# Start-up order of the macaron kernel: the fourth tile's load, first norm and first feed-forward half moved earlier, with the attention-bias preparation

A Trainium2 kernel in Tile, reviewed for correctness before it was run.

## The reference

~~~python
import numpy as np
import jax
import jax.numpy as jnp
def _softmax(x, axis=-1):
    return jax.nn.softmax(x, axis=axis)
def _gelu(x):
    return jax.nn.gelu(x, approximate=True)
def _silu(x):
    return jax.nn.silu(x)
def _sigmoid(x):
    return jax.nn.sigmoid(x)
def _layernorm(x, axis=-1, eps=1e-05):
    m = jnp.mean(x, axis=axis, keepdims=True)
    v = jnp.var(x, axis=axis, keepdims=True)
    return (x - m) / jnp.sqrt(v + eps)
def _scatter_add(tgt, idx, src, axis=0):
    return tgt.at[idx].add(src)
def _segment_sum(src, seg, n):
    return jax.ops.segment_sum(src, seg, n)
kernel_name = 'mk_macaron_d1_jaxref_r2_50e679'
def setup_inputs(seed: int=0):
    np.random.seed(seed)
    _w = jnp.asarray
    def _L0_attn_setup():
        import jax, jax.numpy as jnp
        import numpy as np
        DIM = 512
        HEADS = 16
        HEAD_DIM = DIM // HEADS
        K = 13
        NS = K // 2
        SCALE = HEAD_DIM ** (-0.5)
        key = jax.random.key(seed)
        ks = jax.random.split(key, 5)
        B, L = (2, 2048)
        x = jax.random.normal(ks[0], (B, L, DIM), jnp.float32)
        qkv_w = jax.random.normal(ks[1], (3 * DIM, DIM), jnp.float32) * 0.02
        qkv_b = jnp.zeros((3 * DIM,), jnp.float32)
        rpb = jax.random.normal(ks[2], (HEADS, 2 * K - 1), jnp.float32) * 0.02
        proj_w = jax.random.normal(ks[3], (DIM, DIM), jnp.float32) * 0.02
        proj_b = jnp.zeros((DIM,), jnp.float32)
        return dict(x=x, qkv_w=qkv_w, qkv_b=qkv_b, rpb=rpb, proj_w=proj_w, proj_b=proj_b)
    _L0_attn_in = _L0_attn_setup()
    def _L0_ffn_setup():
        import jax, jax.numpy as jnp
        import numpy as np
        BLOCK_SIZE = 32
        FP6_E2M3_MAX = 7.5
        def _build_fp6_e2m3_grid():
            vals = set()
            for bits in range(64):
                s = bits >> 5 & 1
                e = bits >> 3 & 3
                m = bits & 7
                v = m / 8.0 if e == 0 else (1.0 + m / 8.0) * 2.0 ** (e - 1)
                vals.add(-v if s else v)
            return np.array(sorted(vals), dtype=np.float32)
        _GRID = jnp.asarray(_build_fp6_e2m3_grid())
        def _nearest_on_grid(x, grid):
            idx = jnp.clip(jnp.searchsorted(grid, x), 0, grid.shape[0] - 1)
            idx_lo = jnp.maximum(idx - 1, 0)
            v_hi = grid[idx]
            v_lo = grid[idx_lo]
            return jnp.where(jnp.abs(x - v_lo) <= jnp.abs(x - v_hi), v_lo, v_hi)
        def _mx_quantize(t, eps=1e-30):
            rows, K = t.shape
            blocks = t.reshape(rows, K // BLOCK_SIZE, BLOCK_SIZE)
            scales = jnp.maximum(jnp.max(jnp.abs(blocks), axis=-1) / FP6_E2M3_MAX, eps)
            q = _nearest_on_grid(blocks / scales[..., None], _GRID)
            return (q, scales)
        key = jax.random.key(seed)
        k1, k2, k3 = jax.random.split(key, 3)
        x = jax.random.normal(k1, (8, 4096, 512), dtype=jnp.float32)
        weight = jax.random.normal(k2, (512, 512), dtype=jnp.float32) * 0.02
        bias = jax.random.normal(k3, (512,), dtype=jnp.float32) * 0.02
        return {'x': x, 'weight': weight, 'bias': bias}
    _L0_ffn_in = _L0_ffn_setup()
    _d = {'L0_attn_x': _L0_attn_in['x'], 'L0_attn_qkv_w': _L0_attn_in['qkv_w'], 'L0_attn_qkv_b': _L0_attn_in['qkv_b'], 'L0_attn_rpb': _L0_attn_in['rpb'], 'L0_attn_proj_w': _L0_attn_in['proj_w'], 'L0_attn_proj_b': _L0_attn_in['proj_b'], 'L0_ffn_weight': _L0_ffn_in['weight'], 'L0_ffn_bias': _L0_ffn_in['bias']}
    _x0 = _d['L0_attn_x']
    _d['L0_attn_x'] = jax.random.normal(jax.random.fold_in(jax.random.key(seed), 1), (4, 4096, 512), dtype=_x0.dtype)
    del _x0
    return _d
def reference(L0_attn_x, L0_attn_qkv_w, L0_attn_qkv_b, L0_attn_rpb, L0_attn_proj_w, L0_attn_proj_b, L0_ffn_weight, L0_ffn_bias):
    def _L0_attn_ref(x, qkv_w, qkv_b, rpb, proj_w, proj_b):
        import jax, jax.numpy as jnp
        import numpy as np
        DIM = 512
        HEADS = 16
        HEAD_DIM = DIM // HEADS
        K = 13
        NS = K // 2
        SCALE = HEAD_DIM ** (-0.5)
        B, L, C = x.shape
        qkv = (x @ qkv_w.T + qkv_b).reshape(B, L, 3, HEADS, HEAD_DIM).transpose(2, 0, 3, 1, 4)
        q, k, v = (qkv[0] * SCALE, qkv[1], qkv[2])
        i = jnp.arange(L)
        ni = jnp.clip(i - NS, 0, L - K)
        pi = NS + jnp.where(i < NS, NS - i, 0) + jnp.where(i + NS >= L, L - i - 1 - NS, 0)
        j = jnp.arange(K)
        nbr = ni[:, None] + j[None, :]
        bidx = pi[:, None] + j[None, :]
        kg = k[:, :, nbr, :]
        vg = v[:, :, nbr, :]
        attn = jnp.einsum('bhld,bhlkd->bhlk', q, kg) + rpb[:, bidx][None]
        attn = jax.nn.softmax(attn, axis=-1)
        out = jnp.einsum('bhlk,bhlkd->bhld', attn, vg)
        out = out.transpose(0, 2, 1, 3).reshape(B, L, C)
        return out @ proj_w.T + proj_b
    def _L0_ffn_ref(x, weight, bias):
        import jax, jax.numpy as jnp
        import numpy as np
        BLOCK_SIZE = 32
        FP6_E2M3_MAX = 7.5
        def _build_fp6_e2m3_grid():
            vals = set()
            for bits in range(64):
                s = bits >> 5 & 1
                e = bits >> 3 & 3
                m = bits & 7
                v = m / 8.0 if e == 0 else (1.0 + m / 8.0) * 2.0 ** (e - 1)
                vals.add(-v if s else v)
            return np.array(sorted(vals), dtype=np.float32)
        _GRID = jnp.asarray(_build_fp6_e2m3_grid())
        def _nearest_on_grid(x, grid):
            idx = jnp.clip(jnp.searchsorted(grid, x), 0, grid.shape[0] - 1)
            idx_lo = jnp.maximum(idx - 1, 0)
            v_hi = grid[idx]
            v_lo = grid[idx_lo]
            return jnp.where(jnp.abs(x - v_lo) <= jnp.abs(x - v_hi), v_lo, v_hi)
        def _mx_quantize(t, eps=1e-30):
            rows, K = t.shape
            blocks = t.reshape(rows, K // BLOCK_SIZE, BLOCK_SIZE)
            scales = jnp.maximum(jnp.max(jnp.abs(blocks), axis=-1) / FP6_E2M3_MAX, eps)
            q = _nearest_on_grid(blocks / scales[..., None], _GRID)
            return (q, scales)
        batch_shape = x.shape[:-1]
        in_features = x.shape[-1]
        x2 = x.astype(jnp.float32).reshape(-1, in_features)
        w2 = weight.astype(jnp.float32)
        xq, xs = _mx_quantize(x2)
        wq, ws = _mx_quantize(w2)
        xd = (xq * xs[..., None]).reshape(x2.shape)
        wd = (wq * ws[..., None]).reshape(w2.shape)
        out = xd @ wd.T + bias
        return out.reshape(*batch_shape, -1)
    x = L0_attn_x
    x = x + 0.5 * _L0_ffn_ref(_layernorm(x, axis=-1), L0_ffn_weight, L0_ffn_bias)
    x = x + _L0_attn_ref(_layernorm(x, axis=-1), L0_attn_qkv_w, L0_attn_qkv_b, L0_attn_rpb, L0_attn_proj_w, L0_attn_proj_b)
    x = x + 0.5 * _L0_ffn_ref(_layernorm(x, axis=-1), L0_ffn_weight, L0_ffn_bias)
    return x
_drawn_inputs = setup_inputs
def setup_inputs(seed=0):
    import zlib
    import numpy as np
    out = dict(_drawn_inputs(seed))
    spreads = {'L0_attn_qkv_b': (0.0, 0.1), 'L0_attn_proj_b': (0.0, 0.1)}
    factors = {'L0_attn_rpb': 48.072, 'L0_ffn_bias': 3.017}
    for name, (base, spread) in spreads.items():
        noise = np.random.default_rng([zlib.crc32(name.encode()), seed]).standard_normal(out[name].shape)
        drawn = base * np.exp(spread * noise) if base else spread * noise
        out[name] = jnp.asarray(drawn.astype(out[name].dtype))
    for name, factor in factors.items():
        out[name] = (out[name] * factor).astype(out[name].dtype)
    return out
~~~

## The kernel before

This version passed the check below.

~~~python
from contextlib import ExitStack
import concourse.bass as bass
import concourse.tile as tile
from concourse import mybir
from concourse.masks import make_identity
from concourse._compat import with_exitstack
F32 = mybir.dt.float32
F16 = mybir.dt.float16
BF16 = mybir.dt.bfloat16
I32 = mybir.dt.int32
F8 = mybir.dt.float8e4
AF = mybir.ActivationFunctionType
ALU = mybir.AluOpType
AX = mybir.AxisListType
PSUM = bass.MemoryType.PSUM
DRAM = bass.MemoryType.DRAM
P = 128
HEADS = 16
NK = 13
NS = NK // 2
QN = 30
KN = QN + NK - 1
QR = 32
KV = 3 * KN
GROUP = 4
GT = GROUP * P
MAXB = 18
PSB = 6
RING = 8 * P
QB = 32
Q_MAX = 7.5
Q_EPS = 1e-30
LN_EPS = 1e-5
F8_SCALE = 64.0
BELOW_ONE = 1.0 - 2.0 ** -24
MASKED = -1e38
XS = 4.0
PS = 1024.0
QO, KO, VO, PO, FO = 0, 512, 1024, 1536, 2048
@with_exitstack
def macaron_kernel(
    ctx: ExitStack,
    tc: tile.TileContext,
    x: bass.AP,
    qkv_w: bass.AP,
    qkv_b: bass.AP,
    rpb: bass.AP,
    proj_w: bass.AP,
    proj_b: bass.AP,
    ffn_w: bass.AP,
    ffn_b: bass.AP,
    out: bass.AP,
):
    nc = tc.nc
    n_batch, length, dim = x.shape
    xf = x.rearrange("b l c -> (b l) c")
    of = out.rearrange("b l c -> (b l) c")
    KC = dim // P
    D = dim // HEADS
    NB = dim // QB
    NREL = 2 * NK - 1
    NT = n_batch * length // P
    NG = length // GT
    QSCALE = D ** -0.5
    assert D == QB == 32 and KC == 4 and rpb.shape == (HEADS, NREL) and length % GT == 0
    const = ctx.enter_context(tc.tile_pool(name="const", bufs=1))
    dram = ctx.enter_context(tc.tile_pool(name="dram", bufs=2, space=DRAM))
    ps_m = ctx.enter_context(tc.tile_pool(name="ps_m", bufs=3, space=PSUM))
    ps_s = ctx.enter_context(tc.tile_pool(name="ps_s", bufs=1, space=PSUM))
    ps_v = ctx.enter_context(tc.tile_pool(name="ps_v", bufs=1, space=PSUM))
    xp = ctx.enter_context(tc.tile_pool(name="xp", bufs=23))
    yp = ctx.enter_context(tc.tile_pool(name="yp", bufs=1))
    sm = ctx.enter_context(tc.tile_pool(name="sm", bufs=2))
    q8p = ctx.enter_context(tc.tile_pool(name="q8p", bufs=1))
    hlp = ctx.enter_context(tc.tile_pool(name="hlp", bufs=1))
    xtp = ctx.enter_context(tc.tile_pool(name="xtp", bufs=3))
    x2p = ctx.enter_context(tc.tile_pool(name="x2p", bufs=2))
    vtp = ctx.enter_context(tc.tile_pool(name="vtp", bufs=2))
    ident = const.tile([P, P], F32, name="ident")
    make_identity(nc, ident)
    nudge = const.tile([P, 1], F32, name="nudge")
    nc.gpsimd.memset(nudge, -(2.0 ** -28) * (1 + 2.0 ** -10))
    least = const.tile([P, 2 * NB], F32, name="least")
    nc.vector.memset(least, F8_SCALE * XS * Q_EPS)
    p_scale = const.tile([P, MAXB], F32, name="p_scale")
    nc.vector.memset(p_scale, PS)
    minus_half = const.tile([P, 2], F32, name="minus_half")
    nc.gpsimd.memset(minus_half, -0.5)
    wt = const.tile([P, 2, KC, 5 * dim], F16, name="wt")
    half_ffn_b = const.tile([P, dim], F32, name="half_ffn_b")
    after_b = const.tile([P, dim], F32, name="after_b")
    qk_b = const.tile([P, 2, KC], F32, name="qk_b")
    coef = const.tile([P, 4], F32, name="coef")
    cf, cp, alpha = coef[:, 0:1], coef[:, 1:2], coef[:, 2:3]
    table = const.tile([P, 3, KC, KN], F32, name="table")
    halo = const.tile([P, KC, 2, 2, KN], F16, name="halo")
    def bc(t, n):
        return t.unsqueeze(2).to_broadcast([t.shape[0], t.shape[1], n])
    def blocks(t):
        return t.rearrange("p (n q) -> p n q", q=QB)
    def tie_to_lower(t):
        nc.vector.scalar_tensor_tensor(t, t, BELOW_ONE, t, ALU.mult, ALU.min)
        ti = t.bitcast(I32)
        nc.vector.tensor_scalar(ti, ti, 1, None, ALU.bitwise_or)
    def product(pm, lhs, rhs):
        n = 0
        for a, b in ((0, 1), (1, 0), (0, 0)):
            for c in range(KC):
                nc.tensor.matmul(
                    pm, lhs(a, c), rhs(b, c), start=(n == 0), stop=(n == 3 * KC - 1)
                )
                n += 1
    slots = {}
    def begin(slot, stage, rank=5):
        slots.setdefault(slot, []).append((rank, stage))
    def run_slot(slot):
        for _, stage in sorted(slots.pop(slot, ()), key=lambda e: e[0]):
            for n, rank in stage:
                begin(slot + n, stage, rank)
                break
    xs, ys = {}, {}
    def load(t):
        xs[t] = xp.tile([P, dim], F32, tag="x", name=f"x{t}")
        nc.sync.dma_start(out=xs[t], in_=xf[t * P : (t + 1) * P, :])
    def statistics(t, which, mv):
        st = sm.tile([P, 6], F32, tag=f"st{which}", name=f"st{which}_{t}")
        nc.vector.bn_stats(st, xs[t])
        nc.vector.bn_aggr(mv, st)
    def factors(t, which, mv, n=1):
        rs = sm.tile([P, n], F32, tag=f"rs{which}{n}", name=f"rs{which}_{t}")
        nc.gpsimd.tensor_scalar(
            rs, mv[:, :n, 1], XS ** -2, LN_EPS * XS ** -2, ALU.mult, ALU.add
        )
        nc.gpsimd.tensor_tensor(rs, rs, minus_half[:, :n], ALU.pow)
        nb = sm.tile([P, n], F32, tag=f"nb{which}{n}", name=f"nb{which}_{t}")
        if n == 1:
            nc.gpsimd.tensor_scalar(nb, mv[:, 0, 0:1], rs, -1.0, ALU.mult, ALU.mult)
        else:
            nc.gpsimd.tensor_tensor(nb, mv[:, :n, 0], rs, ALU.mult)
            nc.gpsimd.tensor_scalar(nb, nb, -1.0, None, ALU.mult)
        return rs, nb
    def high(y, hl):
        nc.scalar.copy(hl[:, :, 0, :], y)
    def low(y, hl, dst):
        nc.vector.tensor_tensor(hl[:, :, 1, :], y, hl[:, :, 0, :], ALU.subtract)
        nc.sync.dma_start_transpose(out=dst, in_=hl.rearrange("p u s k -> p (u s k)"))
    held = []
    together = {}
    def enlist(slot, t, which):
        together.setdefault(slot, ([], []))[0].append((t, which))
    def moments(slot, t, which):
        tiles, mv = together[slot]
        if not mv:
            mv.append(sm.tile([P, 2, 2], F32, tag="mv", bufs=4, name=f"mv{slot}"))
        statistics(t, which, mv[0][:, tiles.index((t, which)), :])
    def quantised_norms(slot):
        tiles, mv = together.pop(slot)
        n = len(tiles)
        rs, nb = factors(slot, "q", mv[0], n)
        yield 1, 1
        spare = tiles[0][0] >= NT - GROUP - 1
        if spare:
            y = xp.tile([P, dim], F32, tag="x", name=f"yq{slot}").unsqueeze(1)
        else:
            y = yp.tile([P, 2, dim], F32, tag="yq", bufs=2, name=f"yq{slot}")[:, :n]
        for u, (t, _) in enumerate(tiles):
            nc.scalar.activation(
                y[:, u], xs[t], AF.Identity, bias=nb[:, u : u + 1], scale=rs[:, u : u + 1]
            )
        yield 1, 1
        yb = y.rearrange("p u (n q) -> p (u n) q", q=QB)
        sc = sm.tile([P, 2 * NB], F32, tag="sc", bufs=4, name=f"sc{slot}")[:, : n * NB]
        nc.vector.tensor_reduce(sc, yb, AX.X, ALU.max, apply_absolute_value=True)
        nc.vector.scalar_tensor_tensor(
            sc, sc, F8_SCALE / Q_MAX, least[:, : n * NB], ALU.mult, ALU.max
        )
        r = sm.tile([P, 2 * NB], F32, tag="r", bufs=4, name=f"r{slot}")[:, : n * NB]
        nc.vector.reciprocal(r, sc)
        yield 1, 1
        mult = nc.vector if spare else nc.gpsimd
        mult.tensor_tensor(yb, yb, bc(r, QB), ALU.mult)
        yield 1, 1
        q8 = q8p.tile([P, 2, dim], F8, tag="q8", name=f"q8_{slot}")[:, :n]
        nc.scalar.activation(q8, y, AF.Identity, bias=nudge, saturate=False)
        yield 1, 3
        mult.tensor_tensor(
            yb, q8.rearrange("p u (n q) -> p (u n) q", q=QB), bc(sc, QB), ALU.mult
        )
        yield 1, 3
        if spare:
            hl = xp.tile([P, dim], F32, tag="x", name=f"hlq{slot}").bitcast(F16)
            hl = hl.rearrange("p (u s k) -> p u s k", u=1, s=2)
        else:
            hl = hlp.tile([P, 2, 2, dim], F16, tag="hlq", name=f"hlq{slot}")[:, :n]
        high(y, hl)
        yield 1, 1
        t0 = tiles[0][0]
        is_held = t0 in HELD and tiles[0][1] == "n3"
        if is_held and t0 >= NT - 13:
            g, i = divmod(t0 - (NT - 13), GROUP)
            if i == 0:
                held.append(x2p.tile([P, 2, KC, GROUP, P], F16, tag="x2", name=f"held{g}"))
            xT = held[g][:, :, :, i, :].unsqueeze(1)
        elif is_held:
            xT = xp.tile([P, dim], F32, tag="x", name=f"xT{slot}").bitcast(F16)
            xT = xT.rearrange("p (u s c q) -> p u s c q", u=1, s=2, c=KC)
        else:
            xT = xtp.tile([P, 2, 2, KC, P], F16, tag="xT", name=f"xT{slot}")
        low(y, hl, xT[:, :n].rearrange("p u s c q -> p (u s c) q"))
        for u, (t, _) in enumerate(tiles):
            ys[t] = xT[:, u]
    def ffn(t, which):
        xT = ys.pop(t)
        pm = ps_m.tile([P, dim], F32, tag="mm", name=f"pm{which}_{t}")
        product(
            pm, lambda s, c: xT[:, s, c, :], lambda s, c: wt[:, s, c, FO : FO + dim]
        )
        yield 1, 8
        nc.vector.scalar_tensor_tensor(xs[t], pm, cf, xs[t], ALU.mult, ALU.add)
    def first_half(t):
        yield from ffn(t, "f1")
        yield 1, 2
        mv = sm.tile([P, 1, 2], F32, tag="mvn2", name=f"mvn2_{t}")
        statistics(t, "n2", mv[:, 0, :])
        yield 1, 2
        rs, nb = factors(t, "n2", mv)
        yield 1, 2
        y = yp.tile([P, 1, dim], F32, tag="yn2", bufs=1, name=f"yn2_{t}")
        nc.scalar.activation(y[:, 0], xs[t], AF.Identity, bias=nb, scale=rs)
        hl = hlp.tile([P, 1, 2, dim], F16, tag="hln2", name=f"hln2_{t}")
        high(y, hl)
        yield 2, 2
        g, i = divmod(t, GROUP)
        if i == 0:
            x2[g] = x2p.tile([P, 2, KC, GROUP, P], F16, tag="x2", name=f"x2_{g}")
        low(y, hl, x2[g][:, :, :, i, :].rearrange("p s c q -> p (s c) q"))
    x2 = {}
    v_dram = {}
    def values(t):
        g, i = divmod(t, GROUP)
        b, in_batch = divmod(t * P, length)
        if in_batch == 0:
            v_dram[b] = dram.tile([2, length, dim], F16, tag="vd", name=f"vd{b}")
        xg = x2[g]
        pm = ps_m.tile([P, dim], F32, tag="mm", name=f"pmv_{t}")
        product(pm, lambda s, c: xg[:, s, c, i, :], lambda s, c: wt[:, s, c, VO : VO + dim])
        yield 1, 7
        vt = vtp.tile([P, 2, dim], F16, tag="vt", name=f"vt{t}")
        nc.scalar.copy(vt[:, 0, :], pm)
        nc.vector.tensor_tensor(vt[:, 1, :], pm, vt[:, 0, :], ALU.subtract)
        nc.sync.dma_start(
            out=v_dram[b][:, in_batch : in_batch + P, :].rearrange("s l c -> l s c"), in_=vt
        )
    n_blocks = -(-length // QN)
    def span(j):
        q0 = min(j * QN, length - QN)
        return q0, min(max(q0 - NS, 0), length - KN)
    def kind(j):
        return 1 if j == 0 else 2 if j == n_blocks - 1 else 0
    def late(j):
        return QR - QN if j == n_blocks - 1 else 0
    group_blocks = []
    done = 0
    for g in range(NG):
        first = done
        while done < n_blocks and span(done)[1] + KN <= (g + 1) * GT:
            done += 1
        assert done - first <= MAXB
        group_blocks.append((first, done))
    assert done == n_blocks
    n_items = n_batch * NG * KC
    qk, probs, stacks = {}, {}, {}
    def item_of(m):
        g, c = divmod(m, KC)
        return g // NG, g % NG, c
    def project_qk(m):
        b, g, c = item_of(m)
        xg = x2[b * NG + g]
        t = qkp.tile([P, 2, 2, KN + GT], F16, tag="qk", name=f"qk{m}")
        qk[m] = t
        pms = []
        def project(s):
            pm = ps_m.tile([P, GT], F32, tag="mm", name=f"pmqk{s}_{m}")
            pms.append(pm)
            o = (QO, KO)[s] + c * P
            product(
                pm,
                lambda a, kc: wt[:, a, kc, o : o + P],
                lambda a, kc: xg[:, a, kc].rearrange("p i q -> p (i q)"),
            )
        def put_high(s):
            bias = qk_b[:, s, c : c + 1]
            nc.scalar.activation(t[:, s, 0, KN:], pms[s], AF.Identity, bias=bias)
        def put_low(s):
            bias = qk_b[:, s, c : c + 1]
            nc.vector.scalar_tensor_tensor(
                t[:, s, 1, KN:], pms[s], bias, t[:, s, 0, KN:], ALU.add, ALU.subtract
            )
        project(0)
        yield 1, 5
        project(1)
        put_high(0)
        if g > 0:
            nc.scalar.copy(t[:, :, :, :KN], halo[:, c])
        yield 1, -1
        put_low(0)
        put_high(1)
        if c == KC - 1:
            del x2[b * NG + g]
        yield 1, 0
        put_low(1)
        yield 2, 8
        if g + 1 < NG:
            nc.scalar.copy(halo[:, c], t[:, :, :, GT:])
    def load_stack(b, g, pair):
        j0, j1 = group_blocks[g]
        st = vsp.tile([P, MAXB, 2 * P], F16, tag="vs", name=f"vs{b}_{g}_{pair}")
        stacks[b, g, pair] = st
        vd = v_dram[b]
        runs = []
        for j in range(j0, j1):
            k0 = span(j)[1]
            if runs and k0 == runs[-1][1] + runs[-1][2] * QN:
                runs[-1][2] += 1
            else:
                runs.append([j - j0, k0, 1])
        for r, s in enumerate((0, 0, 1)):
            if r == 2:
                yield STEP, 9
            for i, k0, n in runs:
                nc.sync.dma_start(
                    out=st[r * KN : (r + 1) * KN, i : i + n, :],
                    in_=bass.AP(
                        vd.tensor, vd.offset + (s * length + k0) * dim + pair * 2 * P,
                        [[dim, KN], [QN * dim, n], [1, 2 * P]],
                    ),
                )
    def softmax(m):
        b, g, c = item_of(m)
        j0, j1 = group_blocks[g]
        n = j1 - j0
        t = qk.pop(m)
        ps = ps_s.tile([P, 3, 2, 256], F32, tag="s", name=f"ps{m}")
        for i in range(n):
            q0, k0 = (KN + at - g * GT for at in span(j0 + i))
            q0 -= late(j0 + i)
            u, w = divmod(i, PSB)
            for part, sides in ((0, 2), (1, 1)):
                for h in range(4):
                    rows = slice(h * D, (h + 1) * D)
                    nc.tensor.matmul(
                        ps[rows, u, :sides, w * KN : (w + 1) * KN],
                        t[rows, 0, part, q0 : q0 + QR], t[rows, 1, :sides, k0 : k0 + KN],
                        start=part == 0, stop=part == 1,
                    )
        def pieces(i, e):
            while i < e:
                u, w = divmod(i, PSB)
                whole = max((e - i) // PSB, 1) if w == 0 else 1
                f = min(e, (u + whole) * PSB)
                yield slice(u, u + whole), slice(w, w + (f - i) // whole)
                i = f
        yield 1, 9
        sf = sfp.tile([P, MAXB, KN], F32, tag="sf", name=f"sf{m}")
        s4 = sf.rearrange("p (u w) k -> p u w k", w=PSB)
        p4 = ps[:, :, :, : PSB * KN].rearrange("p u a (w k) -> p a u w k", k=KN)
        first = 1 if kind(j0) == 1 else 0
        last = n - (1 if kind(j1 - 1) == 2 else 0)
        for i, e in ((0, first), (first, last), (last, n)):
            for u, w in pieces(i, e):
                o = s4[:, u, w, :]
                bias = table[:, kind(j0 + i), c, :].unsqueeze(1).unsqueeze(1).to_broadcast(o.shape)
                nc.vector.tensor_tensor(o, p4[:, 0, u, w, :], bias, ALU.add)
        for u, w in pieces(0, n):
            o = s4[:, u, w, :]
            nc.vector.tensor_tensor(o, o, p4[:, 1, u, w, :], ALU.add)
        yield 1, 2
        s = sf[:, :n, :]
        top = sm.tile([P, MAXB], F32, tag="top", name=f"top{m}")
        nc.vector.tensor_reduce(top[:, :n], s, AX.X, ALU.max)
        yield 1, 4
        nc.gpsimd.tensor_tensor(s, s, bc(top[:, :n], KN), ALU.subtract)
        yield 1, 9
        nc.scalar.activation(s, s, AF.Exp, scale=alpha)
        yield 1, 4
        total = sm.tile([P, MAXB], F32, tag="total", name=f"total{m}")
        nc.vector.tensor_reduce(total[:, :n], s, AX.X, ALU.add)
        nc.vector.reciprocal(total[:, :n], total[:, :n])
        nc.vector.tensor_tensor(total[:, :n], total[:, :n], p_scale[:, :n], ALU.mult)
        yield 1, 4
        nc.gpsimd.tensor_tensor(s, s, bc(total[:, :n], KN), ALU.mult)
        yield 2, 8
        p = p_tile
        ph = p[:, :n, :KN]
        nc.scalar.copy(ph, s)
        nc.scalar.copy(p[:, :n, 2 * KN : KV], ph)
        yield 2, 4
        nc.gpsimd.tensor_tensor(p[:, :n, KN : 2 * KN], s, ph, ALU.subtract)
        pT = ptp.tile([P, MAXB, P], F16, tag="pT", name=f"pT{m}")
        nc.sync.dma_start_transpose(out=pT[:, :n, :], in_=p[:, :n, :].rearrange("p n k -> p (n k)"))
        probs[m] = pT
    def attend(m):
        b, g, c = item_of(m)
        j0, j1 = group_blocks[g]
        n = j1 - j0
        pT = probs.pop(m)
        st = stacks[b, g, c // 2]
        col = (c % 2) * P
        per = n if n * QN <= 512 else -(-n // 2)
        pv = ps_v.tile([P, 2, 512], F32, tag="v", name=f"pv{m}")
        for i in range(n):
            u, w = divmod(i, per)
            r = late(j0 + i)
            for h in range(4):
                nc.tensor.matmul(
                    pv[h * D : (h + 1) * D, u, w * QN : (w + 1) * QN],
                    st[:KV, i, col + h * D : col + (h + 1) * D],
                    pT[:KV, i, h * QR + r : h * QR + r + QN],
                    start=True, stop=True,
                )
        runs = []
        for i in range(n):
            u, w = divmod(i, per)
            q0 = b * length + (j0 + i) * QN
            skip = b * length + span(j0 + i)[0]
            skip = q0 - skip
            at, q, e = w * QN + skip, q0, QN - skip
            while e:
                k = min(e, (q // RING + 1) * RING - q)
                r = runs[-1] if runs else None
                if r and r[0] == u and r[1] + r[3] == at and q % RING:
                    r[3] += k
                else:
                    runs.append([u, at, q, k])
                at, q, e = at + k, q + k, e - k
        if c % 2 == 1:
            del stacks[b, g, c // 2]
        yield 1, 0
        for u, at, q, k in runs:
            r = q % RING
            nc.scalar.activation(
                ring[:, 0, c, r : r + k], pv[:, u, at : at + k], AF.Copy, scale=1.0 / PS
            )
        yield 1, 0
        for u, at, q, k in runs:
            r = q % RING
            nc.vector.scalar_tensor_tensor(
                ring[:, 1, c, r : r + k], pv[:, u, at : at + k], 1.0 / PS, ring[:, 0, c, r : r + k],
                ALU.mult, ALU.subtract,
            )
    def project_out(t, slot):
        r = t * P % RING
        pm = ps_m.tile([P, dim], F32, tag="mm", name=f"pmo_{t}")
        product(
            pm, lambda s, c: ring[:, s, c, r : r + P], lambda s, c: wt[:, s, c, PO : PO + dim]
        )
        yield 1, 8
        nc.vector.scalar_tensor_tensor(xs[t], pm, cp, xs[t], ALU.mult, ALU.add)
        moments(slot, t, "n3")
    def second_half(t):
        yield from ffn(t, "f2")
        nc.sync.dma_start(out=of[t * P : (t + 1) * P, :], in_=xs.pop(t))
    EARLY = 3
    STEP = 7
    F1, V, QK, SC, PV, OUT, F2 = 5, 2 * STEP + 6, 5 * STEP + 3, 6 * STEP, 8 * STEP + 3, 13 * STEP + 2, 12
    def add_bias(t, b):
        nc.gpsimd.tensor_tensor(xs[t], xs[t], b, ALU.add)
    def one(f, *args):
        f(*args)
        return
        yield
    HELD = range(NT - 18, NT - 7)
    LAST = NT - GROUP - 1
    def out_slot(t):
        i = t - LAST
        if i >= 0:
            return (n_items - 1) * STEP + PV + 3 + 2 * i
        if i >= 1 - GROUP:
            return LAST * STEP + PV + 21 + 4 * i
        return t * STEP + OUT
    def second_slot(t):
        i = t - LAST
        if t == HELD[-1]:
            return out_slot(NT - 1) + 7
        if t in HELD:
            return (n_items - 1) * STEP + PV - (16, 13, 10, 9, 8, 6, 5, 4, 3, 2)[t - HELD[0]]
        if i in (-2, -1):
            return out_slot(NT - 1) + 3 + i
        return out_slot(t) + F2
    for t in range(NT):
        k = t * STEP
        begin(k - 18, one(load, t), 0)
        enlist(k - 10, t, "n1")
        if not 0 < t < EARLY:
            begin(k - 11, one(moments, k - 10, t, "n1"), 1)
        begin(k + F1, first_half(t))
        begin(k + V, values(t))
        begin(k + F1, one(add_bias, t, half_ffn_b), 8)
        at = out_slot(t)
        begin(at - 5, one(add_bias, t, after_b), 8)
        n3 = at + (3 if t in HELD else 2)
        enlist(n3, t, "n3")
        begin(at, project_out(t, n3))
        begin(at + 6 if t < LAST else second_slot(t) - 2, one(add_bias, t, half_ffn_b), 8)
        begin(second_slot(t), second_half(t))
    for slot in together:
        if slot >= EARLY * STEP - 10:
            begin(slot, quantised_norms(slot), 1)
    for m in range(n_items):
        k = m * STEP
        begin(k + QK, project_qk(m))
        begin(k + SC, softmax(m), 6)
        begin(k + PV, attend(m), 6)
    for n in range(n_batch * NG):
        k = n * GROUP * STEP
        b, g = divmod(n, NG)
        begin(k + 6 * STEP + 4, load_stack(b, g, 0), 9)
        begin(k + 8 * STEP + 4, load_stack(b, g, 1), 9)
    with tc.tile_pool(name="setup", bufs=1) as sp, tc.tile_pool(name="scratch", bufs=2) as scr:
        fw = sp.tile([P, KC, dim], F32, name="fw")
        b12 = sp.tile([3 * KC, P], F32, name="b12")
        rp = sp.tile([HEADS, NREL + 2 * (QR - 1)], F32, name="rp")
        for o in range(KC):
            nc.sync.dma_start(out=fw[:, o, :], in_=ffn_w[o * P : (o + 1) * P, :])
        nc.scalar.dma_start(out=half_ffn_b, in_=ffn_b.partition_broadcast(P))
        nc.scalar.dma_start(out=after_b, in_=proj_b.partition_broadcast(P))
        nc.scalar.dma_start(out=b12, in_=qkv_b.rearrange("(c p) -> c p", p=P))
        nc.gpsimd.memset(rp, 0.0)
        nc.scalar.dma_start(out=rp[:, QR - 1 : QR - 1 + NREL], in_=rpb)
        rows = {}
        sq = sp.tile([P, 5 * KC], F32, name="sq")
        first = min(slots)
        for slot in range(first, first + EARLY * STEP, STEP):
            run_slot(slot)
        for _ in quantised_norms(-10):
            pass
        chunks = (8, 9, 10, 11, 12, 13, 14, 15, 0, 4, 1, 5, 2, 6, 3, 7)
        for o in chunks:
            w, i = (qkv_w, o) if o < 3 * KC else (proj_w, o - 3 * KC)
            rows[o] = xp.tile([P, dim], F32, tag="x", name=f"rows{o}")
            nc.sync.dma_start(out=rows[o], in_=w[i * P : (i + 1) * P, :])
        for o in (*range(4 * KC, 5 * KC), *chunks):
            src = fw[:, o - 4 * KC, :] if o >= 4 * KC else rows[o]
            junk = scr.tile([P, dim], BF16, tag="junk", name=f"junk{o}")
            nc.scalar.activation(junk, src, AF.Square, accum_out=sq[:, o : o + 1])
        ptb = ps_m.tile([P, 512], F32, tag="mm", name="ptb")
        nc.tensor.transpose(ptb[:, : 3 * KC], b12, ident[: 3 * KC, : 3 * KC])
        bT = sp.tile([P, 3 * KC], F32, name="bT")
        nc.vector.tensor_copy(bT, ptb[:, : 3 * KC])
        b2 = sp.tile([P, 3 * KC], F32, name="b2")
        nc.vector.scalar_tensor_tensor(b2, bT, 2.0 ** -8, bT, ALU.mult, ALU.mult)
        nc.vector.tensor_tensor(sq[:, : 3 * KC], sq[:, : 3 * KC], b2, ALU.add)
        top5 = sp.tile([P, 5], F32, name="top5")
        up = sp.tile([P, 5], F32, name="up")
        down = sp.tile([P, 5], F32, name="down")
        def powers(lo, hi):
            w = hi - lo
            nc.vector.tensor_reduce(
                top5[:, lo:hi], sq[:, lo * KC : hi * KC].rearrange("p (m c) -> p m c", c=KC),
                AX.X, ALU.max,
            )
            ptn = ps_m.tile([P, 512], F32, tag="mm", name=f"ptn{lo}")
            nc.tensor.transpose(ptn[:w, :P], top5[:, lo:hi], ident)
            most = sp.tile([w, 1], F32, name=f"most{lo}")
            nc.vector.tensor_reduce(most, ptn[:w, :P], AX.X, ALU.max)
            diag = sp.tile([w, w], F32, name=f"diag{lo}")
            nc.vector.tensor_scalar(diag, ident[:w, :w], most, 2.0, ALU.mult, ALU.mult)
            ones_w = sp.tile([w, P], F32, name=f"ones{lo}")
            nc.gpsimd.memset(ones_w, 1.0)
            pb = ps_m.tile([P, 512], F32, tag="mm", name=f"pb{lo}")
            nc.tensor.matmul(pb[:, :w], ones_w, diag, start=True, stop=True)
            e = sp.tile([P, w], I32, name=f"e{lo}")
            nc.vector.tensor_copy(e.bitcast(F32), pb[:, :w])
            nc.vector.tensor_scalar(e, e, 23, None, ALU.logical_shift_right)
            nc.vector.tensor_scalar(e, e, 131, None, ALU.add)
            nc.vector.tensor_scalar(e, e, 1, None, ALU.logical_shift_right)
            nc.vector.tensor_scalar(e, e, 97, None, ALU.max)
            u, d = up[:, lo:hi].bitcast(I32), down[:, lo:hi].bitcast(I32)
            nc.vector.tensor_scalar(u, e, -1, 264, ALU.mult, ALU.add)
            nc.vector.tensor_scalar(u, u, 23, None, ALU.logical_shift_left)
            nc.vector.tensor_scalar(d, e, -10, None, ALU.add)
            nc.vector.tensor_scalar(d, d, 23, None, ALU.logical_shift_left)
        powers(4, 5)
        nc.vector.tensor_scalar(cf, down[:, 4:5], 0.5 / XS, None, ALU.mult)
        nc.gpsimd.tensor_scalar(half_ffn_b, half_ffn_b, 0.5, None, ALU.mult)
        def put_weights(o, hl):
            return nc.sync.dma_start_transpose(
                out=wt.rearrange("p s c o -> p (s c) o")[:, :, o * P : (o + 1) * P],
                in_=hl.rearrange("p s k -> p (s k)"),
            )
        def small(name):
            return sp.tile([P, KC * NB], F32, name=name)
        w_abs, w_sc, w_hi, w_lo, w_r = (
            small(s) for s in ("w_abs", "w_sc", "w_hi", "w_lo", "w_r")
        )
        def split_scale():
            nc.vector.tensor_scalar(
                w_hi.bitcast(I32), w_sc.bitcast(I32), -4096, None, ALU.bitwise_and
            )
            nc.vector.tensor_tensor(w_lo, w_sc, w_hi, ALU.subtract)
        for o in range(KC):
            nc.vector.tensor_reduce(
                w_abs[:, o * NB : (o + 1) * NB], blocks(fw[:, o, :]), AX.X, ALU.max,
                apply_absolute_value=True,
            )
        nc.vector.tensor_scalar(w_sc, w_abs, 1.0 / Q_MAX, None, ALU.mult)
        split_scale()
        nc.vector.scalar_tensor_tensor(w_abs, w_hi, -Q_MAX, w_abs, ALU.mult, ALU.add)
        nc.vector.scalar_tensor_tensor(w_abs, w_lo, -Q_MAX, w_abs, ALU.mult, ALU.add)
        nc.vector.scalar_tensor_tensor(w_sc, w_abs, 1.0 / Q_MAX, w_sc, ALU.mult, ALU.add)
        nc.vector.tensor_scalar(w_sc, w_sc, Q_EPS, None, ALU.max)
        nc.vector.reciprocal(w_r, w_sc)
        split_scale()
        w_back = small("w_back")
        nc.vector.tensor_scalar(w_back, w_sc, up[:, 4:5], F8_SCALE, ALU.mult, ALU.mult)
        def large(name, o, dt=F32):
            return scr.tile(
                [P, NB, QB], dt, tag=name, bufs=3 if name == "wu_" else KC, name=f"{name}{o}"
            )
        for o in range(KC):
            fwb = blocks(fw[:, o, :])
            def per(t):
                return bc(t[:, o * NB : (o + 1) * NB], QB)
            qh, q0 = large("wqh_", o, F16), large("wq0_", o)
            nc.vector.tensor_tensor(qh, fwb, per(w_r), ALU.mult)
            for i, b in enumerate((w_hi, w_lo)):
                u = large("wu_", f"{o}_{i}")
                nc.gpsimd.tensor_tensor(u, qh, per(b), ALU.mult)
                nc.vector.tensor_tensor(fwb, fwb, u, ALU.subtract)
            nc.vector.tensor_tensor(q0, fwb, per(w_r), ALU.mult)
            nc.vector.tensor_tensor(q0, q0, qh, ALU.add)
            q0f = q0.rearrange("p n q -> p (n q)")
            tie_to_lower(q0f)
            w8 = large("w8_", o, F8)
            nc.scalar.activation(
                w8.rearrange("p n q -> p (n q)"), q0f, AF.Copy, scale=1.0 / F8_SCALE,
                saturate=False,
            )
            nc.gpsimd.tensor_tensor(fwb, w8, per(w_back), ALU.mult)
            hl = scr.tile([P, 2, dim], F16, tag="whl", bufs=4, name=f"whlf{o}")
            nc.scalar.copy(hl[:, 0, :], fw[:, o, :])
            nc.vector.tensor_tensor(hl[:, 1, :], fw[:, o, :], hl[:, 0, :], ALU.subtract)
            put_weights(4 * KC + o, hl)
        for t in range(1, EARLY):
            moments(t * STEP - 10, t, "n1")
            for _ in quantised_norms(t * STEP - 10):
                pass
        ctx.enter_context(tc.manual_schedule())
        def put_scaled(o):
            s = up[:, o // KC : o // KC + 1]
            hl = scr.tile([P, 2, dim], F16, tag="whl", bufs=4, name=f"whl{o}")
            nc.scalar.activation(hl[:, 0, :], rows[o], AF.Copy, scale=s)
            yield 1, 9
            nc.vector.scalar_tensor_tensor(
                hl[:, 1, :], rows[o], s, hl[:, 0, :], ALU.mult, ALU.subtract
            )
            put_weights(o, hl)
        su, sd = up, down
        tab = sp.tile([P, 1], F32, name="tab")
        vb = sp.tile([P, KC], F32, name="vb")
        def scales():
            powers(0, 4)
            nc.vector.tensor_scalar(cp, sd[:, 2:3], sd[:, 3:4], 1.0 / XS, ALU.mult, ALU.mult)
            nc.vector.tensor_scalar(
                alpha, sd[:, 0:1], sd[:, 1:2], QSCALE * XS ** -2, ALU.mult, ALU.mult
            )
            nc.vector.tensor_scalar(
                tab, su[:, 0:1], su[:, 1:2], XS ** 2 / QSCALE, ALU.mult, ALU.mult
            )
            for s in (0, 1):
                nc.vector.tensor_scalar(
                    qk_b[:, s, :], bT[:, s * KC : (s + 1) * KC], su[:, s : s + 1], XS,
                    ALU.mult, ALU.mult,
                )
            nc.vector.tensor_scalar(
                vb, bT[:, 2 * KC :], su[:, 2:3], XS, ALU.mult, ALU.mult
            )
        def attention_bias():
            vbx = sp.tile([P, 2, KC, P], F16, name="vbx")
            nc.scalar.copy(vbx[:, 0], bc(vb, P))
            nc.vector.tensor_tensor(vbx[:, 1], bc(vb, P), vbx[:, 0], ALU.subtract)
            yield 3, 9
            pmb = ps_m.tile([P, dim], F32, tag="mm", name="pmb")
            product(pmb, lambda s, c: vbx[:, s, c, :], lambda s, c: wt[:, s, c, PO : PO + dim])
            yield 1, 9
            nc.vector.scalar_tensor_tensor(after_b, pmb, cp, after_b, ALU.mult, ALU.add)
        W = NREL + 2 * (QR - 1)
        rd = dram.tile([HEADS, QR, W], F32, tag="rd", name="rd")
        nc.sync.dma_start(out=rd, in_=rp.unsqueeze(1).to_broadcast([HEADS, QR, W]))
        shifted = sp.tile([P, KC, KN + NK - 1], F32, name="shifted")
        for h in range(4):
            nc.sync.dma_start(
                out=shifted[h * QR : (h + 1) * QR],
                in_=bass.AP(
                    rd.tensor, rd.offset + h * QR * W + QR - 1,
                    [[W - 1, QR], [4 * QR * W, KC], [1, KN + NK - 1]],
                ),
            )
        mask = sp.tile([QR, 3, KN], F32, name="mask")
        nc.gpsimd.memset(mask, 0.0)
        def keep(k, lo, hi, base, key, query):
            nc.gpsimd.affine_select(
                mask[:, k, lo:hi], mask[:, k, lo:hi], pattern=[[key, hi - lo]],
                compare_op=ALU.is_ge, fill=MASKED, base=base + key * lo, channel_multiplier=query,
            )
        keep(0, 0, KN, 0, 1, -1)
        keep(0, 0, KN, NK - 1, -1, 1)
        keep(1, 0, KN, NS, 1, -1)
        keep(1, NK, KN, NS, -1, 1)
        skip = QR - QN
        keep(2, 0, KN, NK - 1 + NS - skip, -1, 1)
        keep(2, 0, KN - NK, -NS + skip, 1, -1)
        masks = sp.tile([P, 3, KN], F32, name="masks")
        for h in range(4):
            nc.sync.dma_start(out=masks[h * QR : (h + 1) * QR], in_=mask)
        def put_table():
            for k, at in enumerate((NS, NK - 1, skip)):
                nc.vector.scalar_tensor_tensor(
                    table[:, k], shifted[:, :, at : at + KN], tab[:P],
                    masks[:, k : k + 1, :].to_broadcast([P, KC, KN]), ALU.mult, ALU.add,
                )
        begin(0, one(scales), 9)
        for slot, o in zip((2, 4, 5, 6, 10, 13, 16, 19, 21, 23, 25, 27, 29, 31, 33, 35), chunks):
            begin(slot, put_scaled(o), 9)
        begin(28, attention_bias(), 9)
        begin(26, one(put_table), 9)
        slot = first
        while slot < QK:
            run_slot(slot)
            slot += 1
    att = ctx.enter_context(tc.tile_pool(name="att", bufs=1))
    qkp = ctx.enter_context(tc.tile_pool(name="qkp", bufs=2))
    sfp = ctx.enter_context(tc.tile_pool(name="sfp", bufs=2))
    ptp = ctx.enter_context(tc.tile_pool(name="ptp", bufs=2))
    vsp = ctx.enter_context(tc.tile_pool(name="vsp", bufs=2))
    ring = att.tile([P, 2, KC, RING], F16, name="ring")
    p_tile = att.tile([P, MAXB, P], F16, name="p")
    nc.gpsimd.memset(p_tile, 0.0)
    while slots:
        run_slot(slot)
        slot += 1
_INS = [
    "L0_attn_x", "L0_attn_qkv_w", "L0_attn_qkv_b", "L0_attn_rpb", "L0_attn_proj_w",
    "L0_attn_proj_b", "L0_ffn_weight", "L0_ffn_bias",
]
def kernel(**inputs):
    import numpy as _np
    import concourse.bacc as _bacc
    from concourse.bass_utils import run_bass_kernel_spmd as _run
    nc = _bacc.Bacc("TRN2", target_bir_lowering=False, num_devices=1)
    arrays, args = {}, []
    for name in _INS:
        a = _np.ascontiguousarray(inputs[name])
        arrays[f"in_{name}_dram"] = a
        args.append(
            nc.dram_tensor(
                f"in_{name}_dram", a.shape, mybir.dt.from_np(a.dtype), kind="ExternalInput"
            ).ap()
        )
    shape = inputs["L0_attn_x"].shape
    args.append(nc.dram_tensor("out_dram", shape, F32, kind="ExternalOutput").ap())
    with tile.TileContext(nc, schedule_with_timeline_sim=True) as tc:
        macaron_kernel(tc, *args)
    r = _run(nc, [arrays], core_ids=[0])
    return r.results[0]["out_dram"]
~~~

## The change

The change fills idle room at the start of the pipeline. Tile 3, the last tile of the first attention group, is loaded in the prologue and normalised from slot 1. Its first feed-forward half runs one step sooner, so the group's normalised inputs are complete earlier. The split of the value bias is prepared at slot 20 instead of 28, while its matmul stays at slot 31, and the test that picks which norms to schedule now goes by tile instead of by slot number.

~~~diff
--- before.py
+++ after.py
@@ -488,24 +488,26 @@
             return out_slot(NT - 1) + 3 + i
         return out_slot(t) + F2
     for t in range(NT):
         k = t * STEP
-        begin(k - 18, one(load, t), 0)
-        enlist(k - 10, t, "n1")
+        sooner = STEP if t == EARLY else 0
+        begin(k - 18 - sooner, one(load, t), 0)
+        slot = k - 10 - (10 if sooner else 0)
+        enlist(slot, t, "n1")
         if not 0 < t < EARLY:
-            begin(k - 11, one(moments, k - 10, t, "n1"), 1)
-        begin(k + F1, first_half(t))
+            begin(slot - 1, one(moments, slot, t, "n1"), 1)
+        begin(k + F1 - sooner, first_half(t))
         begin(k + V, values(t))
-        begin(k + F1, one(add_bias, t, half_ffn_b), 8)
+        begin(k + F1 - sooner, one(add_bias, t, half_ffn_b), 8)
         at = out_slot(t)
         begin(at - 5, one(add_bias, t, after_b), 8)
         n3 = at + (3 if t in HELD else 2)
         enlist(n3, t, "n3")
         begin(at, project_out(t, n3))
         begin(at + 6 if t < LAST else second_slot(t) - 2, one(add_bias, t, half_ffn_b), 8)
         begin(second_slot(t), second_half(t))
     for slot in together:
-        if slot >= EARLY * STEP - 10:
+        if together[slot][0][0][1] == "n3" or together[slot][0][0][0] >= EARLY:
             begin(slot, quantised_norms(slot), 1)
     for m in range(n_items):
         k = m * STEP
         begin(k + QK, project_qk(m))
@@ -678,9 +680,9 @@
         def attention_bias():
             vbx = sp.tile([P, 2, KC, P], F16, name="vbx")
             nc.scalar.copy(vbx[:, 0], bc(vb, P))
             nc.vector.tensor_tensor(vbx[:, 1], bc(vb, P), vbx[:, 0], ALU.subtract)
-            yield 3, 9
+            yield 11, 9
             pmb = ps_m.tile([P, dim], F32, tag="mm", name="pmb")
             product(pmb, lambda s, c: vbx[:, s, c, :], lambda s, c: wt[:, s, c, PO : PO + dim])
             yield 1, 9
             nc.vector.scalar_tensor_tensor(after_b, pmb, cp, after_b, ALU.mult, ALU.add)
@@ -721,9 +723,9 @@
                 )
         begin(0, one(scales), 9)
         for slot, o in zip((2, 4, 5, 6, 10, 13, 16, 19, 21, 23, 25, 27, 29, 31, 33, 35), chunks):
             begin(slot, put_scaled(o), 9)
-        begin(28, attention_bias(), 9)
+        begin(20, attention_bias(), 9)
         begin(26, one(put_table), 9)
         slot = first
         while slot < QK:
             run_slot(slot)
~~~

## The check

The check is the build for the chip, then a run in the instruction-level simulator with its race detector on. The run must end, and the outputs must be finite and agree with the reference within bounds. The ways it can end:

A. it passes
B. a data race: two accesses to the same memory (SBUF, PSUM or DRAM) that nothing orders, a PSUM bank conflict among them
C. a semaphore race: a wait that different increments can meet, or an increment or clear that is not ordered with a wait and can change what the wait sees
D. deadlock or hang: instructions wait on each other for ever, whether the build finds the cycle, the simulator stops, or the run times out
E. NaN or inf turns up in an output or on the way
F. wrong values: finite, but they differ from the reference by more than the check allows
G. a read of memory that was never written or still holds another tile's data, or an access out of bounds
H. the build refuses the kernel: no space, an operand or instruction that the hardware rules do not allow, or a check of the builder such as low-precision accumulation
I. the chip stops the program with an error

## The review, before the run

**Slot arithmetic.** For `t == EARLY`, k = 21 and `sooner` = 7.
- The load is at -4, moments at 0, `quantised_norms` at 1..8, and `first_half(3)` at 21+5-7 = 19.
- Tile 2 has k = 14, so `first_half(2)` is also at 19.

Two first halves now run in lockstep, where every other pair is 7 slots apart.

**Checked and safe.**
- Load: the prologue runs -18, -11 and -4, so `load(3)` is issued there. `xp` then holds 4 x tiles and 16 `rows`, 20 of 23.
- New filter: slots -10, -3 and 4 start with n1 of tiles 0..2 and stay excluded. Slot 1 is tile 3 and is included. Shared slots list their n3 entry first, so they pass.
- `one(moments, slot, ...)` binds `slot` when called, so reusing the name does no harm.
- `xT`, 3 buffers: tiles 0, 1 and 2 hold all three. Tile 3 writes at slot 8, after `ffn(0)` read its tile at slot 5. Tile 4 writes at 25.
- `mm`, 3 banks: both ffn products at 19 plus `values(0)` at 20 make exactly 3. The first two are drained at slot 20 rank 8.
- `mvn2`, `rsn21`, `nbn21`, `stn2`: two buffers each, enough for two tiles.
- `xs[3]`: moments at 0, the norm's read at 2, bias add at 19, ffn add at 20. The arithmetic keeps its order.
- `attention_bias`: `vb` is made at slot 0. Projection chunks 12..15 finish by slot 20, and the product is still at 31.
- No hand-written semaphore is touched.

**Least trusted: `yn2` and `hln2`, one buffer each.**
- At slot 23 `first_half(2)` writes `y = yp.tile([P, 1, dim], F32, tag="yn2", bufs=1, ...)` and its `hl`, then does `yield 2, 2`.
- `low(y, hl, ...)` for tile 2 reads both on the Vector engine at slot 25, rank 2.
- Still in slot 23, `first_half(3)` emits its own `yn2` activation on the Scalar engine. That write needs the only slot, which is free only after `low` of tile 2.

This matters because slots 0 onward come after `tc.manual_schedule()`, so emission order should be each engine's order. The Trainium skill (PSUM — Partial Sum Buffer) says Scalar and Vector queues are strict FIFO, so a blocked head blocks everything behind it.

First cycle, through the norm of tile 4 (started at slot 18):
1. Scalar, slot 23: tile 3's `yn2` write waits for Vector's `low` of tile 2 at slot 25.
2. Scalar, slot 24: `high` for tile 4 sits behind that write.
3. Vector, slot 25, rank 1: tile 4's `low` needs that `high`, and it precedes tile 2's `low` at rank 2.

Second cycle, through `put_scaled(4)`:
1. Its Scalar activation is at slot 23, rank 9, behind the blocked write.
2. Its Vector subtract is at slot 24 and needs that activation.
3. Tile 2's `low` at slot 25 is behind that subtract.

`hln2` adds the same dependence. In the old timing tile 2's `low` was at 25 and tile 3's `yn2` write at 30, so one buffer was enough.

A wait on a reader emitted later is not fatal in itself. Near the end, tile 121's `yq` write at slot 936 precedes tile 119's `low` in the same slot. There, no Vector work ahead of that `low` needs later Scalar work, so no cycle closes. Here two close.

**Remaining doubt.** If the manual mode still lets ready work pass a blocked tile write, the scheduler would issue slot 24's Scalar work first and the kernel would only lose time. The fine slot and rank ordering of the code suggests the order is kept as written. The slot cycle would then be found at build time.

Races and stale reads are unlikely, since Tile orders every reuse.

Chances: A 19, B 2, C 1, D 72, E 1, F 2, G 1, H 2, I 0.

Forecast: D

## The result

The version deadlocked.

~~~text
DeadlockException: Deadlock detected!
Tile yn2_3_702 (needed by I-703, InstActivation from kernel.py::229) is waiting for a slot of tag 'yn2' of pool 'yp' (bufs=1); all of that tag's slots are held by yn2_2_698.
If the tiles on a line above must be live at the same time, raise bufs= for their tag or give some of them another tag.
  line 764, in kernel: with tile.TileContext(nc, schedule_with_timeline_sim=True) as tc:
~~~

## The repair

A later version passed the same check. Against the failing version:

~~~diff
--- before.py
+++ after.py
@@ -489,9 +489,9 @@
         return out_slot(t) + F2
     for t in range(NT):
         k = t * STEP
-        sooner = STEP if t == EARLY else 0
-        begin(k - 18 - sooner, one(load, t), 0)
-        slot = k - 10 - (10 if sooner else 0)
+        sooner = (0, 2, 5, STEP)[t] if t <= EARLY else 0
+        begin(k - 18 - (STEP if t == EARLY else 0), one(load, t), 0)
+        slot = k - 10 - (10 if t == EARLY else 0)
         enlist(slot, t, "n1")
         if not 0 < t < EARLY:
             begin(slot - 1, one(moments, slot, t, "n1"), 1)
~~~

## Why

**The lines.** The change gives `sooner = STEP if t == EARLY else 0` and starts `begin(k + F1 - sooner, first_half(t))`. With `STEP` 7 and `F1` 5, tile 2 starts at 14 + 5 = 19 and tile 3 at 21 + 5 - 7 = 19. `first_half` takes its normalised tile as `yp.tile([P, 1, dim], F32, tag="yn2", bufs=1, ...)`, which serves one tile at a time.

**Code order.** From start s, the `yn2` activation is emitted at s + 4 and `low(y, hl, ...)`, its last reader, at s + 6. For s = 19 these are slots 23 and 25. In slot 23 both stages have rank 2, and `run_slot` sorts stably on rank alone. The stages were begun in the order of `t`, so `yn2_2` is written first. The write of `yn2_3` follows in the same slot. The `low` that frees `yn2_2` comes two slots later. The waiter is `yn2_3` and the holder is `yn2_2`, as the message says.

**Why it never ends.** A write that waits for a reader emitted later need not be fatal. In the version that passed, tile 121's `yq` write at slot 936 precedes tile 119's `low`, which frees its buffer. Here the Vector work ahead of `low` needs Scalar work that sits behind the blocked write:
- Tile 4's norm starts at slot 18. Its `high` is Scalar work at slot 24. Its `low` is Vector work at slot 25, rank 1, ahead of tile 2's `low` at rank 2.
- `put_scaled(4)` has its Scalar activation at slot 23, rank 9. Its Vector subtract at slot 24 comes before tile 2's `low`.

Either chain closes a cycle, provided each engine keeps code order after `tc.manual_schedule()`. Before the change tile 3 started at 26 and wrote `yn2` at 30, after tile 2's `low` at 25.

**The repair.** The curing line is `sooner = (0, 2, 5, STEP)[t] if t <= EARLY else 0`, through the unchanged `begin(k + F1 - sooner, first_half(t))`.

| Tile | start | `yn2` write | `low` |
|---|---|---|---|
| 0 | 5 | 9 | 11 |
| 1 | 10 | 14 | 16 |
| 2 | 14 | 18 | 20 |
| 3 | 19 | 23 | 25 |

Every write now follows the previous tile's `low`. Tile 3 keeps its early place, and tiles 1 and 2 move out of its way. The single-buffered `hln2`, written in the same stage as `yn2`, is separated too. This is a cure, since the wait no longer points at later code.

The other two changed lines replace uses of `sooner` with `t == EARLY`. They leave every load and norm slot where the failing version had it. They break no cycle. They keep the new offsets of tiles 1 and 2 from moving those tiles' loads and norms; the prologue runs the loads from slots `STEP` apart, counted from `first`, and addresses the norms at `t * STEP - 10`. The moves of `load(3)`, of tile 3's norm and of `attention_bias` stay in the version that passed, so none of them was the fault.

**Not settled.** The message names one waiter and one holder, not the rest of the cycle. It does not say which chain the builder met. Two buffers for `yn2` and `hln2` would also remove this wait by the same count; that was not run, and whether the space allows it is not shown.

## On a chip

The build stops, so nothing reaches a chip. If this order were issued with its waits, Scalar would wait for a Vector read queued behind work that needs Scalar, and the kernel would hang; this rests on the Trainium skill, PSUM — Partial Sum Buffer, which gives both engines' queues as strict FIFO.

## The review in hindsight

The review named the fault, the tag and the letter. The deciding step was to compute both start slots ("Two first halves now run in lockstep, where every other pair is 7 slots apart"; tiles 3 and 4 are in fact 14 apart, at 19 and 33, which does not touch the finding) and then carry them through the yields to the single-buffered `yn2`: written at 23 for both tiles, freed at 25.

It also did not stop at a reader that is emitted later. It traced Vector work that needs later Scalar work, and set against it the `yq` case of tiles 121 and 119, which has that shape and passed. Both chains it listed follow from the slots and ranks in the code.

The open point it kept, whether manual mode lets ready work pass a blocked write, was a fair one. The result fits the reading that it does not. The message confirms the waiter and the holder but not the chains.

## What to carry to other kernels

When one stage of a hand-ordered pipeline is moved, recompute its start slot beside its neighbours' and carry both through every yield to each tag with few buffers, those with one first. The next tile's first write should come after the previous tile's last read in code order. Where it comes earlier, check whether that read, or work ahead of it on its engine, needs, directly or through another engine, the blocked write or something queued behind it, or whether the read is itself queued behind that write. If it has, either space the neighbours out, as the repair did here, or give the tag another buffer, as the tool's message advises.
